# A change to a kernel

A Trainium2 kernel in Tile for eight cores. Each change is traced through the code before it is run; then its result is given, and at the end why.

## The inputs

From the reference program:

~~~python
kernel_name = 'mk_decoder_preln_d1_seqx_r4_139960'
~~~

The reference program's inputs, by name, type and shape, before any split over the cores:

~~~text
x: bfloat16 [8, 112, 512]
ctx_2048: bfloat16 [8, 375, 512]
L0_attn_W_K: bfloat16 [16, 128, 512]
L0_attn_W_Q: bfloat16 [16, 128, 512]
L0_attn_W_V: bfloat16 [16, 128, 512]
L0_attn_W_O: bfloat16 [512, 2048]
L0_xattn_Wq: bfloat16 [512, 512]
L0_xattn_Wk: bfloat16 [512, 512]
L0_xattn_Wv: bfloat16 [512, 512]
L0_ffn_gate_w: bfloat16 [8, 512]
L0_ffn_expert_gate: bfloat16 [8, 352, 512]
L0_ffn_expert_up: bfloat16 [8, 352, 512]
L0_ffn_expert_down: bfloat16 [8, 512, 352]
L0_ffn_shared_gate: bfloat16 [704, 512]
L0_ffn_shared_up: bfloat16 [704, 512]
L0_ffn_shared_down: bfloat16 [512, 704]
~~~

## The kernel

This version passes the check below. Parts that the changes do not touch are left out, as marked.

~~~python
from concourse import bass, mybir
from concourse.kernels.custom_comms.mesh import (
    tile_mesh_allgather_device,
    tile_mesh_alltoall_device,
)
from concourse.masks import make_identity
A = ("core_a", "core_b", "hbm")
BF = mybir.dt.bfloat16
F32 = mybir.dt.float32
U32 = mybir.dt.uint32
I32 = mybir.dt.int32
SEED = float(0x5F3759DF - 0x400000)
ACT = mybir.ActivationFunctionType
OP = mybir.AluOpType
AX = mybir.AxisListType
G8 = [list(range(8))]
PE_ = {mybir.EngineType.PE}
ALL3 = {mybir.EngineType.PE, mybir.EngineType.DVE, mybir.EngineType.Activation}
ALL4 = {mybir.EngineType.PE, mybir.EngineType.DVE, mybir.EngineType.Activation, mybir.EngineType.Pool}
T = 112
D = 512
M = 375
KT = 125
I = 352
CAP = 64
BOUND = 4.0
ISH = 88
NEG = -1.0e10 / 128.0**0.5
# ... lines 29 to 43 left out
def kernel(tc, ins, outs):
    nc = tc.nc
    V, S, P, TE = nc.vector, nc.scalar, nc.gpsimd, nc.tensor
    with tc.sbuf_pool(name="sb", bufs=1) as sb:
        def tl(shape, dt, name, tag=None, bufs=1):
            return sb.tile(shape, dt, name=name, tag=tag or name, bufs=bufs)
        n_ps = [0]
        cur = [None]
        def ptile(shape, dt, name, tag, bufs):
            n_ps[0] += 1
            return cur[0].tile(shape, dt, name=f"{name}_{n_ps[0]}", tag=tag, bufs=bufs)
        def pbk(shape, dt, name):
            return ptile(shape, dt, name, "bk", 8)
        n_st = [0]
        def st():
            n_st[0] += 1
            return f"s{n_st[0]}"
        n_ev = [0]
        def evac(out, in_, eng=None):
            if eng is None:
                eng = "v" if n_ev[0] % 2 == 0 else "s"
                n_ev[0] += 1
            if eng == "v":
                V.tensor_copy(out=out, in_=in_)
            else:
                S.copy(out=out, in_=in_)
        xb = tl([T, D], BF, "xb")
# ... lines 71 to 82 left out
        V.memset(wz[:].bitcast(F32), 0.0)
        mhalf = tl([T, 1], F32, "mhalf")
        P.memset(mhalf[:], -0.5)
        ident = tl([128, 128], BF, "ident")
        make_identity(nc, ident[:])
        mask = tl([T, T], BF, "mask")
        P.memset(mask[:], 0.0)
        P.affine_select(out=mask[:], in_=mask[:], compare_op=OP.is_ge, fill=NEG, base=0, pattern=[[-1, T]], channel_multiplier=1)
        warm = tl([128, 1], F32, "warm")
        P.memset(warm[:], 0.0)
# ... lines 93 to 98 left out
        def rsqrt(y, hx, tmp):
            return [
                lambda: V.tensor_scalar(out=y.bitcast(I32), in0=hx.bitcast(I32), scalar1=-0.5, scalar2=SEED, op0=OP.mult, op1=OP.add),
                lambda: V.tensor_tensor(out=tmp, in0=y, in1=y, op=OP.mult),
                lambda: V.tensor_tensor(out=tmp, in0=tmp, in1=hx, op=OP.mult),
                lambda: V.scalar_tensor_tensor(out=tmp, in0=tmp, scalar=5.0 / 3.0, in1=tmp, op0=OP.subtract, op1=OP.mult),
                lambda: V.scalar_tensor_tensor(out=y, in0=tmp, scalar=1.25, in1=y, op0=OP.add, op1=OP.mult),
            ]
        A2A, AG = {"rearrange": "R P S F -> S P R F"}, {"repeat": "R p f -> S p R f"}
        def exchange(outs, n, stream=None):
            return tc.collective(replica_groups=G8, shared_outs=outs, sems=n, stream=stream or st())
        def send(cc, i, out, in_, kind):
            cc.wait_inc(cc.sems[i], cc.remote_dma_broadcast_einops(out, in_, remote_sem=cc.sems[i], **kind), acquire=[out])
        def layernorm(src, name, st=None):
            if st is None:
                st = tl([T, 6], F32, f"st{name}")
                V.bn_stats(out=st[:], in_=src)
                st = st[:]
            mv = tl([T, 2], F32, f"mv{name}")
            V.bn_aggr(out=mv[:], in_=st)
            rs = tl([T, 2], F32, f"rs{name}")
            V.tensor_scalar_add(out=rs[:, 0:1], in0=mv[:, 1:2], scalar1=1e-5)
            P.tensor_tensor(out=rs[:, 1:2], in0=rs[:, 0:1], in1=mhalf[:], op=OP.pow)
            xn = tl([T, D], BF, f"xn{name}")
            V.tensor_scalar(out=xn[:], in0=src, scalar1=mv[:, 0:1], scalar2=rs[:, 1:2], op0=OP.subtract, op1=OP.mult)
            return xn, mv
        def transpose_tokens(xn, name):
            pt = pbk([128, 4, T], BF, f"pt{name}")
            for c in range(4):
                TE.transpose(pt[:, c, :], xn[:, c * 128:(c + 1) * 128], ident[0:T, 0:T])
            xt = tl([128, 4, T], BF, f"xt{name}")
            V.tensor_copy(out=xt[:], in_=pt[:])
            return xt
        with tc.psum_pool(name="ps1", bufs=1) as ps1:
            cur[0] = ps1
            with tc.manual_schedule(engines=ALL4):
                pw = pbk([128, 512], F32, "pwz")
                def warm_up(n, first=False, last=False):
                    for i in range(n):
                        TE.matmul(pw[:], lhsT=wz[:, 0:128], rhs=wz[:], start=first and i == 0, stop=last and i == n - 1)
# ... lines 139 to 147 left out
                def w_trans(i, eng):
                    pt = pbk([128, 4, 256], BF, "ptw")
                    for h in range(2):
                        for c in range(4):
                            TE.transpose(pt[:, c, h * 128:(h + 1) * 128], wqkv_n[i][:, h, c * 128:(c + 1) * 128], ident[:])
                    w = tl([128, 4, 256], BF, f"w{i}T")
                    evac(w[:], pt[:], eng)
                    wT.append(w)
                w_trans(0, "s")
                mvw = tl([64, 2], F32, "mvw")
                V.bn_aggr(out=mvw[:], in_=stw[:])
                V.tensor_scalar(out=xw_n[:, 0, :], in0=xw_n[:, 0, :], scalar1=mvw[:, 0:1], scalar2=None, op0=OP.subtract)
                w_trans(1, "v")
# ... lines 161 to 170 left out
                def late(t, first, src, gate):
                    P.tensor_copy(out=first, in_=gate)
                    nc.sync.dma_start(out=t, in_=src)
# ... lines 174 to 188 left out
                P.memset(tri[:], 1.0)
                P.affine_select(out=tri[:], in_=tri[:], compare_op=OP.is_ge, fill=0.0, base=0, pattern=[[1, T]], channel_multiplier=-1)
                iotas = tl([T, CAP], F32, "iotas")
                P.iota(iotas[:], pattern=[[1, CAP]], base=1, channel_multiplier=0, allow_small_or_imprecise_dtypes=True)
# ... lines 193 to 195 left out
                P.memset(nbound[:], -BOUND)
                iota8 = tl([T, 8], F32, "iota8")
                P.iota(iota8[:], pattern=[[1, 8]], base=0, channel_multiplier=0, allow_small_or_imprecise_dtypes=True)
                warm_up(3, last=True)
                qT = tl([128, 2, 8 * T], BF, "qT")
# ... lines 201 to 203 left out
                def a_qk(h):
                    for w, dst, sc in ((wT[0], qT, 128.0**-0.5), (wT[1], kT, None)):
                        for half in range(2):
# ... lines 207 to 215 left out
                            o = dst[:, h, half * 448:half * 448 + 448]
                            if sc is None:
                                evac(o, pp[:], "sv"[half])
                            elif half == 0:
                                S.mul(out=o, in_=pp[:], mul=sc)
                            else:
                                V.tensor_scalar_mul(out=o, in0=pp[:], scalar1=sc)
                def a_v():
                    for bp in range(4):
                        pp = pbk([T, 512], F32, "pv")
                        for j in range(2):
                            for c in range(4):
                                TE.matmul(pp[:, j * 256:j * 256 + 256], lhsT=xnTv[:, bp * 2 + j, c, :], rhs=wT[2][:, c, :], start=c == 0, stop=c == 3)
                        evac(vtok[:, bp * 2:bp * 2 + 2, :, 0:128], pp[:].rearrange("p (b h f) -> p b h f", b=2, h=2), "sv"[bp % 2])
                def sl(g, j):
                    a = (g % 2) * 4 + j
                    return slice(a * T, a * T + T)
                pes, zns = {}, {}
                rcs = tl([T, 16], F32, "rcs")
                def a_s2(g):
                    h = g // 2
                    pST = pbk([T, 4, T], F32, "pST")
                    for j in range(4):
                        TE.matmul(pST[:, j, :], lhsT=kT[:, h, sl(g, j)], rhs=qT[:, h, sl(g, j)], start=True, stop=False)
                        TE.matmul(pST[:, j, :], lhsT=mask[:], rhs=ident[0:T, 0:T], start=False, stop=True)
                    pe = tl([T, 4, T], BF, f"pe{g}", tag="pe", bufs=4)
                    S.activation(out=pe[:], in_=pST[:], func=ACT.Exp)
                    pes[g] = pe
                def a_s3(g):
# ... lines 245 to 247 left out
                    for u in range(2):
# ... lines 249 to 253 left out
                        if u == 0:
                            V.tensor_tensor(out=zn[:, 0:2, :], in0=pz[:, :, 0:128], in1=rc.unsqueeze(2).to_broadcast([T, 2, 128]), op=OP.mult)
                        else:
                            for i in range(2):
                                S.mul(out=zn[:, 2 + i, :], in_=pz[:, i, 0:128], mul=rc[:, i:i + 1])
                def a_s4(g):
                    h = g // 2
                    pt = pbk([128, 4, T], BF, "ptz")
                    for j in range(4):
                        TE.transpose(pt[:, j, :], zns[g][:, j, :], ident[0:T, 0:T])
                    evac(zT[:, h, (g % 2) * 4:(g % 2) * 4 + 4, :], pt[:], "sv"[g % 2])
# ... lines 265 to 283 left out
                mvg = tl([8, 2], F32, "mvg")
                V.bn_aggr(out=mvg[:], in_=stg[:])
                gw_c = tl([8, 2, D], BF, "gwc")
                V.tensor_scalar(out=gw_c[:, 0, :], in0=gw_n[:], scalar1=mvg[:, 0:1], scalar2=None, op0=OP.subtract)
# ... lines 288 to 299 left out
                def kv_mm(k, w):
                    pp = pbk([KT, 512], F32, "pkv")
                    for c in range(4):
                        TE.matmul(pp[:].rearrange("p (r j) -> p r j", r=8), lhsT=cT[:, c, k, :], rhs=xwTv[:, :, 1 + w, c, :], start=c == 0, stop=c == 3)
                    return pp[:].rearrange("p (h d t) -> p h d t", h=16, t=2)
                def kv_out(k, w, kv, eng):
                    hs = slice(16 * w, 16 * w + 16)
                    evac(kraw[:, k, hs], kv[:, :, :, 0], eng)
                    evac(vaug[:, k, hs, 0:16], kv[:, :, :, 1], eng)
                def kv_proj(k):
                    kv_out(k, 0, kv_mm(k, 0), "s")
                    kv_out(k, 1, kv_mm(k, 1), "v")
                def k_square(k):
                    S.activation(out=sqk[:, k], in_=kraw[:, k], func=ACT.Square)
                def k_sum(k):
                    V.tensor_reduce(out=ssk[:, k, :], in_=sqk[:, k], axis=AX.X, op=OP.add)
                def k_norm(o):
                    y, hx, tmp = rk[:, 0, o], sskf[:, o], rk[:, 1, o]
                    V.tensor_scalar(out=hx, in0=hx, scalar1=16e-6, scalar2=0.5 / 2.25, op0=OP.add, op1=OP.mult)
                    return rsqrt(y, hx, tmp)
                def k_scale(k, h0, h1, eng=P):
                    eng.tensor_tensor(out=kpad[:, k, h0:h1, 0:16], in0=kraw[:, k, h0:h1], in1=rk[:, 0, k * 32 + h0:k * 32 + h1].unsqueeze(2).to_broadcast([KT, h1 - h0, 16]), op=OP.mult)
                def k_trans(k, g0, g1, pt=None):
                    pt = pbk([128, 8, 128], BF, "ptk") if pt is None else pt
                    for g in range(g0, g1):
                        TE.transpose(pt[:, g, 0:KT], kpad[:, k, 4 * g:4 * g + 4, :].rearrange("p h d -> p (h d)"), ident[0:KT, 0:KT])
                    return pt
                def k_move(k, g0, g1, eng, pt):
                    evac(kTx[:, g0:g1, k * KT:(k + 1) * KT], pt[:, g0:g1, 0:KT], eng)
            with exchange([zr[:]], 2, "z") as cc:
                with tc.manual_schedule(engines=ALL4):
# ... lines 331 to 338 left out
                    ok = tl([T, 16], BF, "ok")
                    V.tensor_tensor(out=ok[:], in0=cl[:], in1=rcs[:], op=OP.is_equal)
                    kv = kv_mm(0, 1)
                    a_s4(0)
# ... lines 343 to 347 left out
                    nk = tl([1, 1], F32, "nk")
                    V.tensor_reduce(out=nk[:], in_=pk[:], axis=AX.X, op=OP.add)
                    sbad = tl([1, 1], I32, "sbad")
                    V.tensor_scalar(out=sbad[:], in0=nk[:], scalar1=16.0 * T, scalar2=None, op0=OP.not_equal)
# ... lines 352 to 375 left out
                    kv20 = kv_mm(2, 0)
                    po = [pbk([T, 256], F32, "po") for _ in range(2)]
                    for a in range(2):
                        TE.matmul(po[a][:], lhsT=ident[0:T, 0:T], rhs=xb[:, 256 * a:256 * a + 256], start=True, stop=False)
                sbad_v = nc.values_load(sbad[0:1, 0:1], min_val=0, max_val=1)
                with tc.If(sbad_v > 0):
                    with tc.For_i(0, 8) as b:
                        fv = tl([T, 1, 2, 129], BF, "sfv")
                        nc.sync.dma_start(out=fv[:], in_=vtok[:, bass.ds(b, 1), :, :])
                        for h in range(2):
# ... lines 386 to 393 left out
                            lm = tl([T, T], BF, f"slm{h}")
                            V.tensor_scalar(out=lm[:], in0=mask[:], scalar1=ng[:], scalar2=None, op0=OP.add)
                            TE.matmul(pST[:], lhsT=fk[:, 0, :], rhs=fq[:, 0, :], start=True, stop=False)
                            TE.matmul(pST[:], lhsT=lm[:], rhs=ident[0:T, 0:T], start=False, stop=True)
# ... lines 398 to 402 left out
                            fz = tl([T, 128], BF, f"sfz{h}")
                            V.tensor_scalar(out=fz[:], in0=pz[:, 0:128], scalar1=frc[:], scalar2=None, op0=OP.mult)
                            TE.transpose(pt[:], fz[:], ident[0:T, 0:T])
                            fzt = tl([128, 1, T], BF, f"szt{h}")
# ... lines 407 to 411 left out
            with tc.manual_schedule(engines=ALL4):
# ... lines 413 to 431 left out
                k_sum(1)
                V.tensor_reduce(out=ssk[:, 2, 0:16], in_=sqk[:, 2, 0:16], axis=AX.X, op=OP.add)
                for f in k_norm(slice(0, 80)):
                    f()
# ... lines 436 to 441 left out
                def out_proj(a, h):
                    for r in range(8):
                        TE.matmul(po[a][:], lhsT=zr[:, h, r, :], rhs=woTv[:, r, h, 256 * a:256 * a + 256], start=False, stop=h == 1 and r == 7)
                def x1_out(a):
                    ds_ = slice(256 * a, 256 * a + 256)
                    S.activation(out=x1b[:, ds_], in_=po[a][:], func=ACT.Identity, bias=nm1[:])
                    S.copy(out=x1[:, ds_], in_=po[a][:])
                def x1_trans(a):
                    pt = pbk([128, 2, T], BF, "pt2")
                    for c in range(2):
                        TE.transpose(pt[:, c, :], x1b[:, 256 * a + c * 128:256 * a + c * 128 + 128], ident[0:T, 0:T])
                    V.tensor_copy(out=xt2[:, 2 * a:2 * a + 2, :], in_=pt[:])
                    if a == 0:
                        k_scale(0, 0, 32, V)
                    V.bn_stats(out=st2[:, a, :], in_=x1b[:, 256 * a:256 * a + 256])
                def q_mm(u, cs):
                    for c in cs:
                        TE.matmul(pqb[u][:].rearrange("p (r j) -> p r j", r=4), lhsT=xt2[:, c, :], rhs=xwTv[:, 4 * u:4 * u + 4, 0, c, :], start=c == 0, stop=c == 3)
# ... lines 460 to 470 left out
                q_mm(0, (0, 1))
                q_mm(1, (0, 1))
                q_mm(0, (2, 3))
                q_mm(1, (2, 3))
                k_move(0, 0, 8, "s", pk0)
                mv2 = tl([T, 2], F32, "mv2")
                V.bn_aggr(out=mv2[:], in_=st2[:].rearrange("p a f -> p (a f)"))
                e2 = tl([T, 1], F32, "e2")
                V.tensor_scalar(out=e2[:], in0=mv2[:, 1:2], scalar1=1e-5, scalar2=8e-6 / 36.0, op0=OP.add, op1=OP.mult)
                pk1 = k_trans(1, 0, 8)
                pk2 = k_trans(2, 0, 4)
                kv = kv_mm(2, 1)
                sq = tl([T, 32, 16], F32, "sqq", tag="wKn")
                ssq = tl([T, 32], F32, "ssq")
                rq = tl([T, 32], F32, "rq")
                rqt = tl([T, 32], F32, "rqt")
                qTx = tl([128, 8, T], BF, "qTx")
                def q_sum(u):
                    hs = slice(16 * u, 16 * u + 16)
                    V.tensor_reduce(out=ssq[:, hs], in_=sq[:, hs], axis=AX.X, op=OP.add)
                def q_norm(u):
                    hs = slice(16 * u, 16 * u + 16)
                    V.tensor_scalar(out=ssq[:, hs], in0=ssq[:, hs], scalar1=0.5 / 36.0, scalar2=e2[:], op0=OP.mult, op1=OP.add)
                    for f in rsqrt(rq[:, hs], ssq[:, hs], rqt[:, hs]):
                        f()
                    V.tensor_tensor(out=qpad[:, hs, 0:16], in0=pqs[u], in1=rq[:, hs].unsqueeze(2).to_broadcast([T, 16, 16]), op=OP.mult)
                def q_trans(u, pt):
                    for g in range(4):
                        TE.transpose(pt[:, g, :], qpad[:, 16 * u + 4 * g:16 * u + 4 * g + 4, :].rearrange("p h d -> p (h d)"), ident[0:T, 0:T])
                    return pt
                def q_move(u, pt):
                    evac(qTx[:, 4 * u:4 * u + 4, :], pt[:], "v")
                for u in range(2):
                    S.activation(out=sq[:, 16 * u:16 * u + 16], in_=pqs[u], func=ACT.Square)
                q_sum(0)
                q_norm(0)
                ptq = q_trans(0, pbk([128, 4, T], BF, "ptq"))
                q_sum(1)
                q_move(0, ptq)
                q_norm(1)
                sdT = tl([ISH, 8, D], BF, "sdT")
                tile_mesh_allgather_device(tc, sdT[:], sd_s[:], "R p f -> S p R f", replica_groups=G8, stream="z")
                k_move(1, 0, 8, "s", pk1)
                k_move(2, 0, 4, "s", pk2)
                kv_out(2, 1, kv, "s")
                x1c = tl([T, D], F32, "x1c", tag="won")
                P.tensor_scalar(out=x1c[:], in0=x1[:], scalar1=mv1[:, 0:1], scalar2=None, op0=OP.subtract)
        with tc.psum_pool(name="ps2", bufs=1, reuse_waits="tile") as ps2:
            cur[0] = ps2
            x2 = tl([T, D], F32, "x2", tag="wVn")
            st3 = tl([T, 2, 6], F32, "st3")
            def x_probs(kt_, q, bias, pe, u):
                pST = ptile([KT, 2, 512], F32, "xST", "xs", 2)
                for k in range(3):
                    for i2 in range(2):
                        i = 2 * u + i2
                        TE.matmul(pST[:, i2, k * T:(k + 1) * T], lhsT=kt_[32 * i:32 * i + 32, k * KT:(k + 1) * KT], rhs=q[32 * i:32 * i + 32, :], start=True, stop=True, tile_position=(32 * i, 0))
                S.activation(out=pe[:, 2 * u:2 * u + 2].rearrange("p i k t -> p i (k t)"), in_=pST[:, :, 0:3 * T], func=ACT.Exp, bias=bias)
            def x_values(va, pe):
                po = ptile([128, T], F32, "po", "po", 1)
                for k in range(3):
                    for i in range(4):
                        TE.matmul(po[32 * i:32 * i + 32, :], lhsT=va[:, k, i, :], rhs=pe[:, i, k, :], start=k == 0, stop=k == 2, tile_position=(0, 32 * i))
                ob = tl([128, T], BF, f"xob{n_ps[0]}", tag="xob", bufs=2)
                V.tensor_copy(out=ob[:], in_=po[:])
                return ob
            PIECE = ((0, 6), (6, 8))
            x2b = tl([T, D], BF, "x2b")
            def x_finish(n, pt):
                g0, g1 = PIECE[n]
                nh = 4 * (g1 - g0)
                ds_ = slice(g0 * 64, g1 * 64)
                p = pt[:, g0:g1, :].rearrange("p g (i d) -> p (g i) d", i=4)
                rc = tl([T, 24], F32, f"xrc{n}")
                at = tl([T, 24, 16], F32, f"xat{n}")
                af = at[:, 0:nh, :].rearrange("p h d -> p (h d)")
                eng = P if n == 0 else V
                return [
                    lambda: V.reciprocal(out=rc[:, 0:nh], in_=p[:, :, 16]),
                    lambda: V.tensor_tensor(out=at[:, 0:nh, :], in0=p[:, :, 0:16], in1=rc[:, 0:nh].unsqueeze(2).to_broadcast([T, nh, 16]), op=OP.mult),
                    lambda: V.tensor_tensor(out=x2b[:, ds_], in0=x1c[:, ds_], in1=af, op=OP.add),
                    lambda: eng.tensor_tensor(out=x2[:, ds_], in0=x1[:, ds_], in1=af, op=OP.add),
                    lambda: V.bn_stats(out=st3[:, n, :], in_=x2[:, ds_]),
                ]
            def route(pt, cs, xtr, eng):
                for c in cs:
                    TE.transpose(pt[:, c - cs[0], :], x2b[:, c * 128:(c + 1) * 128], ident[0:T, 0:T])
                evac(xtr[:, cs[0]:cs[-1] + 1, :], pt[:, 0:len(cs), :], eng)
            def route_mm(pl, xtr, cs):
                for c in cs:
                    for u in range(2):
                        TE.matmul(pl[:], lhsT=xtr[:, c, :], rhs=gwT[:, c, u, :], start=c == 0 and u == 0, stop=c == 3 and u == 1)
            CH = ((0, 128), (128, 128), (256, 96))
            egT = tl([128, 2, 4, I], BF, "egT")
            def eg_trans(i, cp):
                pt = pbk([128, 2, 512], BF, "pte") if cur[0] is not ps2 else ptile([128, 2, 512], BF, "pte", "po", 1)
                for cc in range(2):
                    c = cp * 2 + cc
                    for m, (o, n) in enumerate(CH):
                        TE.transpose(pt[:, cc, o:o + n], eg_n[0:n, i, m, c * 128:(c + 1) * 128], ident[0:n, 0:n])
                return pt
            def eg_evac(i, cp, pt):
                evac(egT[:, i, cp * 2:cp * 2 + 2, :], pt[:, :, 0:I], "s")
            ptx = ptile([T, 8, 128], BF, "ptx", "ptx", 1)
            xtr = tl([128, 4, T], BF, "xtr")
            with tc.manual_schedule(engines=ALL3):
                pes, obs = [], []
                def x_trans(g):
                    TE.transpose(ptx[:, g, :], obs[g][:], ident[:])
                def x_check():
                    pc = ptile([1, 2], F32, "pc", "fil", 1)
                    TE.matmul(pc[:], lhsT=ones[:], rhs=chk2[:], start=True, stop=True)
                    V.tensor_reduce(out=nok[:], in_=pc[:], axis=AX.X, op=OP.add)
                    V.tensor_scalar(out=xbad[:], in0=nok[:], scalar1=256.0, scalar2=None, op0=OP.not_equal)
                chk = tl([128, 2], F32, "chk")
                chk2 = tl([128, 2], BF, "chk2")
                V.memset(chk[:], 0.0)
                def x_norms(i):
                    y, hx, tmp, o = ((rk[:, 0, :], sskf, rk[:, 1, :], chk[0:KT, 0:1]), (rq[:], ssq[:], rqt[:], chk[0:T, 1:2]))[i]
                    V.scalar_tensor_tensor(out=tmp, in0=y, scalar=4.5, in1=y, op0=OP.mult, op1=OP.mult)
                    V.tensor_tensor(out=tmp, in0=tmp, in1=hx, op=OP.mult)
                    V.tensor_reduce(out=o, in_=tmp, axis=AX.X, op=OP.max)
                nok = tl([1, 1], F32, "nok")
                xbad = tl([1, 1], I32, "xbad")
                V.tensor_tensor(out=sqk[:, 2, 16:32], in0=kraw[:, 2, 16:32], in1=kraw[:, 2, 16:32], op=OP.mult)
                V.tensor_reduce(out=ssk[:, 2, 16:32], in_=sqk[:, 2, 16:32], axis=AX.X, op=OP.add)
                for g in range(8):
                    pes.append(tl([KT, 4, 3, T], BF, f"xpe{g}", tag="xpe", bufs=3))
                    x_probs(kTx[:, g, :], qTx[:, g, :], nbound[:], pes[g], 0)
                    if g >= 2:
                        x_trans(g - 2)
                    if g == 2:
                        q_move(1, q_trans(1, ptile([128, 4, T], BF, "ptq", "fil", 1)))
                    if g == 3:
                        k_move(2, 4, 8, "v", k_trans(2, 4, 8, ptile([128, 8, 128], BF, "ptk", "fil", 1)))
                    if g == 7:
                        fin0 = x_finish(0, ptx)
                        fin0[0]()
                        fin0[1]()
                    x_probs(kTx[:, g, :], qTx[:, g, :], nbound[:], pes[g], 1)
                    if g >= 1:
                        obs.append(x_values(vaug[:, :, 4 * g - 4:4 * g, :], pes[g - 1]))
                    if g == 1:
                        for f in k_norm(slice(80, 96)):
                            f()
                        k_scale(2, 16, 32, V)
                    if g == 4:
                        x_norms(0)
                    if g == 5:
                        x_norms(1)
                        V.tensor_scalar(out=chk2[:], in0=chk[:], scalar1=1.02, scalar2=None, op0=OP.is_le)
                    if g == 6:
                        x_check()
                fin0[2]()
                fin0[3]()
                x_trans(6)
                obs.append(x_values(vaug[:, :, 28:32, :], pes[7]))
                fin1 = x_finish(1, ptx)
                route(ptile([128, 3, T], BF, "ptr", "fil", 1), (0, 1, 2), xtr, "s")
                x_trans(7)
                fin0[4]()
                for f in fin1[0:3]:
                    f()
                eg_evac(0, 0, eg_trans(0, 0))
                pl = ptile([T, 8], F32, "pl", "fil", 1)
                route_mm(pl, xtr, (0, 1, 2))
                route(ptile([128, 1, T], BF, "ptr", "po", 1), (3,), xtr, "v")
                fin1[3]()
                fin1[4]()
                route_mm(pl, xtr, (3,))
            xbad_v = nc.values_load(xbad[0:1, 0:1], min_val=0, max_val=1)
            with tc.If(xbad_v > 0):
                att = tl([T, 32, 16], F32, "att", tag="xnT")
                with tc.For_i(0, 8) as g:
                    fq = tl([128, 1, T], BF, "fq")
                    nc.sync.dma_start(out=fq[:], in_=qTx[:, bass.ds(g, 1), :])
                    fk = tl([128, 1, M], BF, "fk")
                    nc.sync.dma_start(out=fk[:], in_=kTx[:, bass.ds(g, 1), :])
                    fv = tl([KT, 3, 4, 32], BF, "fv")
                    nc.sync.dma_start(out=fv[:], in_=vaug[:, :, bass.ds(g * 4, 4), :])
                    fp = tl([T, 4, 32], BF, "fp")
                    nc.sync.dma_start(out=fp[:], in_=qpad[:, bass.ds(g * 4, 4), :])
                    for u in range(2):
                        pS = ptile([T, 2, 512], F32, "xS", "xs", 2)
                        for i2 in range(2):
                            i = u * 2 + i2
                            TE.matmul(pS[:, i2, 0:M], lhsT=fq[32 * i:32 * i + 32, 0, :], rhs=fk[32 * i:32 * i + 32, 0, :], start=True, stop=True, tile_position=(32 * i, 0))
                        V.tensor_reduce(out=fp[:, 2 * u:2 * u + 2, 16:17], in_=pS[:, :, 0:M], axis=AX.X, op=OP.max, negate=True)
                    pq2 = ptile([128, T], BF, "ptq2", "po", 1)
                    TE.transpose(pq2[:], fp[:].rearrange("p h d -> p (h d)"), ident[0:T, 0:T])
                    q2 = tl([128, T], BF, "q2")
                    S.copy(out=q2[:], in_=pq2[:])
                    pe = tl([KT, 4, 3, T], BF, "fpe", tag="xpe", bufs=3)
                    for u in range(2):
                        x_probs(fk[:, 0, :], q2, 0.0, pe, u)
                    pty = ptile([T, 4, 32], BF, "pty", "po", 1)
                    TE.transpose(pty[:].rearrange("p i d -> p (i d)"), x_values(fv[:], pe)[:], ident[:])
                    frc = tl([T, 4], F32, "frc")
                    V.reciprocal(out=frc[:], in_=pty[:, :, 16])
                    fa = tl([T, 4, 16], F32, "fa")
                    V.tensor_tensor(out=fa[:], in0=pty[:, :, 0:16], in1=frc[:].unsqueeze(2).to_broadcast([T, 4, 16]), op=OP.mult)
                    nc.sync.dma_start(out=att[:, bass.ds(g * 4, 4), :], in_=fa[:])
                V.tensor_tensor(out=x2[:], in0=x1[:], in1=att[:].rearrange("p h d -> p (h d)"), op=OP.add)
                V.tensor_tensor(out=x2b[:], in0=x1c[:], in1=att[:].rearrange("p h d -> p (h d)"), op=OP.add)
                for c in range(4):
                    route(ptile([128, 1, T], BF, "ptr", "po", 1), (c,), xtr, "v")
                route_mm(pl, xtr, range(4))
                for n, (g0, g1) in enumerate(PIECE):
                    V.bn_stats(out=st3[:, n, :], in_=x2[:, g0 * 64:g1 * 64])
            with tc.manual_schedule(engines=ALL3):
                m8 = tl([T, 8], F32, "m8")
                V.max(out=m8[:], in_=pl[:])
                mv3 = tl([T, 2], F32, "mv3")
                V.bn_aggr(out=mv3[:], in_=st3[:].rearrange("p a f -> p (a f)"))
                rs3 = tl([T, 2], F32, "rs3")
                V.tensor_scalar_add(out=rs3[:, 0:1], in0=mv3[:, 1:2], scalar1=1e-5)
                P.tensor_tensor(out=rs3[:, 1:2], in0=rs3[:, 0:1], in1=mhalf[:], op=OP.pow)
                i8 = tl([T, 8], U32, "i8")
                V.max_index(out=i8[:], in_max=m8[:], in_values=pl[:])
        with tc.psum_pool(name="ps3", bufs=1, reuse_waits="tile") as ps3:
            cur[0] = ps3
            with tc.manual_schedule(engines=ALL4):
                edT = tl([128, 3, D], BF, "edT")
                def ed_trans(m):
                    o, n = CH[m]
                    pt = pbk([128, D], BF, "pted")
                    for c in range(4):
                        TE.transpose(pt[0:n, c * 128:(c + 1) * 128], ed_n[:, c, o:o + n], ident[:])
                    return pt
                i8f = tl([T, 8], F32, "i8f")
                V.tensor_copy(out=i8f[:], in_=i8[:])
                hot0 = tl([T, 8], F32, "hot0")
                V.tensor_scalar(out=hot0[:], in0=iota8[:], scalar1=i8f[:, 0:1], scalar2=None, op0=OP.is_equal)
                sel = tl([T, 8], BF, "sel")
                V.scalar_tensor_tensor(out=sel[:], in0=iota8[:], scalar=i8f[:, 1:2], in1=hot0[:], op0=OP.is_equal, op1=OP.add)
                nmr = tl([T, 2], F32, "nmr")
                V.tensor_scalar(out=nmr[:, 0:1], in0=mv3[:, 0:1], scalar1=rs3[:, 1:2], scalar2=-1.0, op0=OP.mult, op1=OP.mult)
                xn3 = tl([T, D], BF, "xn3")
                xn3_act = lambda: S.activation(out=xn3[:], in_=x2[:], func=ACT.Identity, bias=nmr[:, 0:1], scale=rs3[:, 1:2])
                pe01 = eg_trans(0, 1)
                eg_evac(0, 1, pe01)
                pe10 = eg_trans(1, 0)
                xn3_act()
                eg_evac(1, 0, pe10)
                pw = pbk([128, 512], F32, "ppos")
                pp = pw[0:T, 0:8]
                pd0 = ed_trans(0)
                for _ in range(2):
                    TE.matmul(pw[:, 128:256], lhsT=wz[:, 0:128], rhs=wz[:, 0:128], start=True, stop=True)
                TE.matmul(pp, lhsT=tri[:], rhs=sel[:], start=True, stop=True)
                pe11 = eg_trans(1, 1)
                pd1 = ed_trans(1)
                pds = [pbk([128, 512], F32, "pd") for _ in range(4)]
                slot = tl([T, 8], F32, "slot")
                V.tensor_tensor(out=slot[:], in0=pp, in1=sel[:], op=OP.mult)
                put = tl([T, 8, CAP], BF, "put")
                V.tensor_tensor(out=put[:], in0=iotas[:].unsqueeze(1).to_broadcast([T, 8, CAP]), in1=slot[:].unsqueeze(2).to_broadcast([T, 8, CAP]), op=OP.is_equal)
                V.tensor_scalar(out=nmr[:, 1:2], in0=m8[:, 0:1], scalar1=rs3[:, 1:2], scalar2=-1.0, op0=OP.mult, op1=OP.mult)
                ex = tl([T, 8], F32, "ex")
                den = tl([T, 1], F32, "den")
                S.activation(out=ex[:], in_=m8[:], func=ACT.Exp, bias=nmr[:, 1:2], scale=rs3[:, 1:2], accum_out=den[:])
                hsh = tl([ISH, 8, T], BF, "hsh")
                shg = {}
                def shared_up(q, js):
                    if q not in shg:
                        shg[q] = [pbk([ISH, 448], F32, "psg") for _ in range(2)]
                    for j in js:
                        r = q * 4 + j
                        for w in range(2):
                            for c in range(4):
                                TE.matmul(shg[q][w][:, j * T:(j + 1) * T], lhsT=sgTv[:, r, c, w, :], rhs=xt3[:, c, :], start=c == 0, stop=c == 3)
                def shared_silu(q):
                    si = tl([ISH, 448], BF, f"ssi{q}")
                    S.activation(out=si[:], in_=shg[q][0][:], func=ACT.Silu)
                    return si
                def shared_mul(q, si):
                    V.tensor_tensor(out=hsh[:, q * 4:q * 4 + 4, :].rearrange("p r t -> p (r t)"), in0=shg[q][1][:], in1=si[:], op=OP.mult)
                xs = tl([128, 8, 4, CAP], BF, "xs", tag="zr")
                for c in range(4):
                    pd = pds[c]
                    TE.matmul(pd[:], lhsT=xn3[:, c * 128:(c + 1) * 128], rhs=put[:].rearrange("p e s -> p (e s)"), start=True, stop=True)
                    evac(xs[:, :, c, :], pd[:].rearrange("p (e s) -> p e s", e=8), "vsvs"[c])
                xt3 = transpose_tokens(xn3, "3")
                eg_evac(1, 1, pe11)
                evac(edT[:, 0, :], pd0[:], "v")
                evac(edT[:, 1, :], pd1[:], "s")
                evac(edT[0:96, 2, :], ed_trans(2)[0:96, :], "s")
                xr = tl([128, 8, 4 * CAP], BF, "xr", tag="zT")
                tile_mesh_alltoall_device(tc, xr[:], xs[:].rearrange("p e c s -> p e (c s)"), replica_groups=G8, stream=st())
                xrv = xr[:].rearrange("p r (c s) -> p r c s", c=4)
                rd = tl([T, 1], F32, "rd")
                V.reciprocal(out=rd[:], in_=den[:])
                pr = tl([T, 2], F32, "pr")
                V.tensor_scalar_mul(out=pr[:], in0=ex[:, 0:2], scalar1=rd[:])
                s2 = tl([T, 1], F32, "s2")
                V.tensor_scalar(out=s2[:], in0=pr[:, 0:1], scalar1=pr[:, 1:2], scalar2=1e-20, op0=OP.add, op1=OP.add)
                rs2 = tl([T, 1], F32, "rs2")
                V.reciprocal(out=rs2[:], in_=s2[:])
                wts = tl([T, 2], F32, "wts")
                V.tensor_scalar_mul(out=wts[:], in0=pr[:], scalar1=rs2[:])
                c0 = tl([T, 8], F32, "c0")
                V.tensor_scalar_mul(out=c0[:], in0=hot0[:], scalar1=wts[:, 0:1])
                c1 = tl([T, 8], F32, "c1")
                V.tensor_scalar(out=c1[:], in0=iota8[:], scalar1=i8f[:, 1:2], scalar2=wts[:, 1:2], op0=OP.is_equal, op1=OP.mult)
                cmb = tl([T, 8], F32, "cmb")
                V.tensor_tensor(out=cmb[:], in0=c0[:], in1=c1[:], op=OP.add)
                over = tl([T, 8], BF, "over")
                V.tensor_scalar(out=over[:], in0=slot[:], scalar1=float(CAP), scalar2=None, op0=OP.is_gt)
                wov = tl([T, 8], F32, "wov")
                V.tensor_tensor(out=wov[:], in0=cmb[:], in1=over[:], op=OP.mult)
                putw = tl([T, 8, 2, CAP], BF, "putw", tag="vtok")
                for u in range(2):
                    P.tensor_tensor(out=putw[:, :, u, :], in0=put[:], in1=cmb[:].unsqueeze(2).to_broadcast([T, 8, CAP]), op=OP.mult)
                shared_up(0, range(4))
                shared_mul(0, shared_silu(0))
                hT = tl([128, 3, 8 * CAP], BF, "hT", tag="cT")
                for m, (o, n) in enumerate(CH):
                    pg = [pbk([128, 512], F32, "peg") for w in range(2)]
                    for w in range(2):
                        for c in range(4):
                            TE.matmul(pg[w][0:n, :].rearrange("p (r s) -> p r s", r=8), lhsT=egT[:, w, c, o:o + n], rhs=xrv[:, :, c, :], start=c == 0, stop=c == 3)
                    si = tl([128, 512], BF, f"esi{m}", tag="esi", bufs=2)
                    S.activation(out=si[0:n, :], in_=pg[0][0:n, :], func=ACT.Silu)
                    V.tensor_tensor(out=hT[0:n, m, :], in0=pg[1][0:n, :], in1=si[0:n, :], op=OP.mult)
                    if m == 1:
                        pt = pbk([128, 8, T], BF, "ptw")
                        for e in range(8):
                            TE.transpose(pt[:, e, :], putw[:, e].rearrange("p u s -> p (u s)"), ident[0:T, 0:T])
                        gat = tl([128, 8, T], BF, "gat")
                        evac(gat[:], pt[:], "s")
                        po8 = pbk([1, 8], F32, "po8")
                        TE.matmul(po8[:], lhsT=ones[0:T, :], rhs=over[:], start=True, stop=True)
                        nov = tl([1, 1], F32, "nov")
                        V.tensor_reduce(out=nov[:], in_=po8[:], axis=AX.X, op=OP.add)
                        novi = tl([1, 1], I32, "novi")
                        V.tensor_scalar(out=novi[:], in0=nov[:], scalar1=0.5, scalar2=None, op0=OP.is_gt)
                        nove = tl([1, 16], I32, "nove")
                        V.tensor_scalar(out=nove[:, 0:8], in0=po8[:], scalar1=0.5, scalar2=None, op0=OP.is_gt)
                y = tl([128, 2, 8, 128], BF, "y", tag="qT")
                yr = tl([128, 2, 8, 128], BF, "yr", tag="kT")
                pys = [[pbk([128, 4, 128], F32, "py") for _ in range(2)] for _ in range(2)]
                def down(c, ms):
                    for m in ms:
                        o, n = CH[m]
                        for r in range(8):
                            for dh in range(2):
                                d0 = c * 256 + dh * 128
                                TE.matmul(pys[c][r // 4][64 * dh:64 * dh + 64, r % 4, :], lhsT=hT[0:n, m, r * CAP:(r + 1) * CAP], rhs=edT[0:n, m, d0:d0 + 128], start=m == 0 and r % 4 == 0, stop=m == 2 and r % 4 == 3, tile_position=(0, 64 * dh))
                def y_send(cc, c):
                    evac(y[:, c, 0:4, :], pys[c][0][:], "v")
                    evac(y[:, c, 4:8, :], pys[c][1][:], "s")
                    send(cc, c, yr[:, c], y[:, c], A2A)
                with exchange([yr[:]], 2) as cc:
                    down(0, (0, 1))
                    down(1, (0,))
                    down(0, (2,))
                    y_send(cc, 0)
                    down(1, (1, 2))
                    y_send(cc, 1)
                    shared_up(1, range(4))
                    shared_mul(1, shared_silu(1))
            nov_v = nc.values_load(novi[0:1, 0:1], min_val=0, max_val=1)
            with tc.If(nov_v > 0):
                wov2 = tl([T, 8], F32, "wov2")
                with tc.For_i(0, 8) as e:
                    nove_v = nc.values_load(nove[0:1, 0:1], min_val=0, max_val=1)
                    with tc.If(nove_v > 0):
                        fg_n = tl([128, 2, 3, D], BF, "fgn", tag="egn")
                        for i, k in enumerate(("gate", "up")):
                            w = ins[f"L0_ffn_expert_{k}"][bass.ds(e, 1), :, :]
                            nc.sync.dma_start(out=fg_n[:, i, 0:2, :], in_=w[:, 0:256, :].rearrange("e (c p) d -> p (e c) d", p=128))
                            nc.sync.dma_start(out=fg_n[0:96, i, 2, :], in_=w[:, 256:352, :].rearrange("e p d -> p (e d)"))
                        fd_n = tl([128, 4, I], BF, "fdn", tag="edn")
                        nc.sync.dma_start(out=fd_n[:], in_=ins["L0_ffn_expert_down"][bass.ds(e, 1), :, :].rearrange("e (c p) f -> p (e c) f", p=128))
                        fgT = tl([128, 2, 4, I], BF, "fgT", tag="egT")
# ... lines 846 to 860 left out
                        for m, (o, n) in enumerate(CH):
# ... lines 862 to 866 left out
                            S.activation(out=si[0:n, 0:T], in_=pg[0:n, 0, :], func=ACT.Silu)
                            V.tensor_tensor(out=fh[0:n, m, :], in0=pg[0:n, 1, :], in1=si[0:n, 0:T], op=OP.mult)
                        pf = pbk([T, D], F32, "pfd")
                        for m, (o, n) in enumerate(CH):
                            TE.matmul(pf[:], lhsT=fh[0:n, m, :], rhs=fdT[0:n, m, :], start=m == 0, stop=m == 2)
                        V.scalar_tensor_tensor(out=x2[:], in0=pf[:], scalar=wov[:, 0:1], in1=x2[:], op0=OP.mult, op1=OP.add)
                    V.tensor_copy(out=wov2[:, 0:7], in_=wov[:, 1:8])
                    V.tensor_copy(out=wov[:, 0:7], in_=wov2[:, 0:7])
# ... lines 875 to 879 left out
            with tc.manual_schedule(engines=PE_), exchange([fin[:]], 2) as cc:
                for c in range(2):
# ... lines 882 to 890 left out
                    for dh in range(2):
                        V.tensor_tensor(out=of[:, dh, :], in0=pf[dh][:], in1=x2v[:, c, dh], op=OP.add)
                    send(cc, c, fin[:, c], of[:].rearrange("p h j -> p (h j)"), AG)
                    nc.sync.dma_start(out=ov[:, :, c * 256:c * 256 + 256], in_=fin[:, c])
~~~

## The check

Each version is built for the chip and then run in the instruction-level simulator with its race detector on. The run must end, and the outputs must be finite and agree with the reference within bounds. A version can fail by a data race, a semaphore race, a deadlock, NaN or inf, wrong values, a read of memory that it has not written, or a refusal by the build. The simulator fills memory that was never written with NaN and refuses most reads of bytes that still belong to an earlier tile. Tile gives a tile its slot at its first write; tiles of one tag take their slots in the order in which the code first writes them, while other ready work may be reordered; a deadlock over slots is found when the kernel is built.

## Change 1, to the kernel above

~~~diff
--- before.py
+++ after.py
@@ -552,6 +552,14 @@
                     lambda: eng.tensor_tensor(out=x2[:, ds_], in0=x1[:, ds_], in1=af, op=OP.add),
                     lambda: V.bn_stats(out=st3[:, n, :], in_=x2[:, ds_]),
                 ]
+            mv3 = tl([T, 2], F32, "mv3")
+            rs3 = tl([T, 2], F32, "rs3")
+            nmr = tl([T, 2], F32, "nmr")
+            def ln3():
+                V.bn_aggr(out=mv3[:], in_=st3[:].rearrange("p a f -> p (a f)"))
+                V.tensor_scalar_add(out=rs3[:, 0:1], in0=mv3[:, 1:2], scalar1=1e-5)
+                P.tensor_tensor(out=rs3[:, 1:2], in0=rs3[:, 0:1], in1=mhalf[:], op=OP.pow)
+                P.tensor_scalar(out=nmr[:, 0:1], in0=mv3[:, 0:1], scalar1=rs3[:, 1:2], scalar2=-1.0, op0=OP.mult, op1=OP.mult)
             def route(pt, cs, xtr, eng):
                 for c in cs:
                     TE.transpose(pt[:, c - cs[0], :], x2b[:, c * 128:(c + 1) * 128], ident[0:T, 0:T])
@@ -563,7 +571,7 @@
             CH = ((0, 128), (128, 128), (256, 96))
             egT = tl([128, 2, 4, I], BF, "egT")
             def eg_trans(i, cp):
-                pt = pbk([128, 2, 512], BF, "pte") if cur[0] is not ps2 else ptile([128, 2, 512], BF, "pte", "po", 1)
+                pt = pbk([128, 2, 512], BF, "pte") if cur[0] is not ps2 else ptile([128, 2, 2, 512], BF, "pte", "xs", 2)[:, 0]
                 for cc in range(2):
                     c = cp * 2 + cc
                     for m, (o, n) in enumerate(CH):
@@ -637,6 +645,7 @@
                 route(ptile([128, 1, T], BF, "ptr", "po", 1), (3,), xtr, "v")
                 fin1[3]()
                 fin1[4]()
+                ln3()
                 route_mm(pl, xtr, (3,))
             xbad_v = nc.values_load(xbad[0:1, 0:1], min_val=0, max_val=1)
             with tc.If(xbad_v > 0):
@@ -677,16 +686,12 @@
                 route_mm(pl, xtr, range(4))
                 for n, (g0, g1) in enumerate(PIECE):
                     V.bn_stats(out=st3[:, n, :], in_=x2[:, g0 * 64:g1 * 64])
+                ln3()
             with tc.manual_schedule(engines=ALL3):
                 m8 = tl([T, 8], F32, "m8")
                 V.max(out=m8[:], in_=pl[:])
-                mv3 = tl([T, 2], F32, "mv3")
-                V.bn_aggr(out=mv3[:], in_=st3[:].rearrange("p a f -> p (a f)"))
-                rs3 = tl([T, 2], F32, "rs3")
-                V.tensor_scalar_add(out=rs3[:, 0:1], in0=mv3[:, 1:2], scalar1=1e-5)
-                P.tensor_tensor(out=rs3[:, 1:2], in0=rs3[:, 0:1], in1=mhalf[:], op=OP.pow)
-                i8 = tl([T, 8], U32, "i8")
-                V.max_index(out=i8[:], in_max=m8[:], in_values=pl[:])
+                sel = tl([T, 8], BF, "sel")
+                V.tensor_scalar(out=sel[:], in0=pl[:], scalar1=m8[:, 1:2], scalar2=None, op0=OP.is_ge)
         with tc.psum_pool(name="ps3", bufs=1, reuse_waits="tile") as ps3:
             cur[0] = ps3
             with tc.manual_schedule(engines=ALL4):
@@ -697,14 +702,6 @@
                     for c in range(4):
                         TE.transpose(pt[0:n, c * 128:(c + 1) * 128], ed_n[:, c, o:o + n], ident[:])
                     return pt
-                i8f = tl([T, 8], F32, "i8f")
-                V.tensor_copy(out=i8f[:], in_=i8[:])
-                hot0 = tl([T, 8], F32, "hot0")
-                V.tensor_scalar(out=hot0[:], in0=iota8[:], scalar1=i8f[:, 0:1], scalar2=None, op0=OP.is_equal)
-                sel = tl([T, 8], BF, "sel")
-                V.scalar_tensor_tensor(out=sel[:], in0=iota8[:], scalar=i8f[:, 1:2], in1=hot0[:], op0=OP.is_equal, op1=OP.add)
-                nmr = tl([T, 2], F32, "nmr")
-                V.tensor_scalar(out=nmr[:, 0:1], in0=mv3[:, 0:1], scalar1=rs3[:, 1:2], scalar2=-1.0, op0=OP.mult, op1=OP.mult)
                 xn3 = tl([T, D], BF, "xn3")
                 xn3_act = lambda: S.activation(out=xn3[:], in_=x2[:], func=ACT.Identity, bias=nmr[:, 0:1], scale=rs3[:, 1:2])
                 pe01 = eg_trans(0, 1)
@@ -725,6 +722,8 @@
                 V.tensor_tensor(out=slot[:], in0=pp, in1=sel[:], op=OP.mult)
                 put = tl([T, 8, CAP], BF, "put")
                 V.tensor_tensor(out=put[:], in0=iotas[:].unsqueeze(1).to_broadcast([T, 8, CAP]), in1=slot[:].unsqueeze(2).to_broadcast([T, 8, CAP]), op=OP.is_equal)
+                i8 = tl([T, 8], U32, "i8")
+                V.max_index(out=i8[:], in_max=m8[:], in_values=pl[:])
                 V.tensor_scalar(out=nmr[:, 1:2], in0=m8[:, 0:1], scalar1=rs3[:, 1:2], scalar2=-1.0, op0=OP.mult, op1=OP.mult)
                 ex = tl([T, 8], F32, "ex")
                 den = tl([T, 1], F32, "den")
@@ -758,6 +757,10 @@
                 xr = tl([128, 8, 4 * CAP], BF, "xr", tag="zT")
                 tile_mesh_alltoall_device(tc, xr[:], xs[:].rearrange("p e c s -> p e (c s)"), replica_groups=G8, stream=st())
                 xrv = xr[:].rearrange("p r (c s) -> p r c s", c=4)
+                i8f = tl([T, 8], F32, "i8f")
+                V.tensor_copy(out=i8f[:], in_=i8[:])
+                hot0 = tl([T, 8], F32, "hot0")
+                V.tensor_scalar(out=hot0[:], in0=iota8[:], scalar1=i8f[:, 0:1], scalar2=None, op0=OP.is_equal)
                 rd = tl([T, 1], F32, "rd")
                 V.reciprocal(out=rd[:], in_=den[:])
                 pr = tl([T, 2], F32, "pr")
~~~

### Trace

1. The diff, hunk by hunk.
- Hunk 1: tiles `mv3` and `rs3` move up within ps2 and `nmr` moves up into it; the new `ln3()` does bn_aggr, an add, a Pool pow and a Pool `tensor_scalar` into `nmr[:, 0:1]`.
- Hunk 2: inside ps2 the `pte` tile changes from tag "po" (1 slot) to tag "xs" (2 slots), shape [128, 2, 2, 512] BF, sliced `[:, 0]`.
- Hunk 3: `ln3()` after `fin1[4]()`.
- Hunk 4: `ln3()` at the end of the xbad `If`; the old mv3/rs3 block goes and `i8`/`max_index` leave ps2; `sel` becomes `pl >= m8[:, 1:2]`.
- Hunk 5: the old `i8f`, `hot0`, `sel` and `nmr` lines leave the head of ps3.
- Hunk 6: `V.max_index(out=i8[:], in_max=m8[:], in_values=pl[:])` now stands in ps3, after `put`.
- Hunk 7: `i8f` and `hot0` are formed after the all-to-all.

2. Statistics in `ln3`. `st3[:, 0, :]` is written by `fin0[4]()` and `st3[:, 1, :]` by `fin1[4]()`. The first `ln3()` follows both. In the `If`, the loop over PIECE rewrites both halves before the second `ln3()`. Pieces of 384 and 128 columns are the same as before, so mv3 has the same inputs.

3. Is the Pool `tensor_scalar` legal, and is it ordered after pow? All its operands, `mv3`, `rs3` and `nmr`, are SBUF tiles, so the Trainium skill's rule that GpSimd cannot access PSUM is not touched. A pointer scalar on Pool already occurs in `P.tensor_scalar(out=x1c[:], ... scalar1=mv1[:, 0:1]`. The Pool pow writes `rs3[:, 1:2]` and the next Pool instruction reads it on the same T=112 partitions, so each core reads only its own 16 partitions. The skill's stale-read warning concerns partitions written by a different core. The data dependence is also visible as one tile, `rs3`.

4. Readers of `nmr` and `rs3`. `xn3_act` reads `nmr[:, 0:1]` and `rs3[:, 1:2]`, both written in ps2 on either path. `nmr[:, 1:2]` is written by V in ps3 before the `ex` activation reads it. No column is read before its write.

5. The `pte` shape. [128, 2, 2, 512] in BF is 2*2*512*2 = 4096 bytes, two banks; `xST` [KT, 2, 512] F32 is also 4096 bytes. The tag keeps its size. `[:, 0]` leaves [128, 2, 512], one bank of 2048 bytes. Transposes reach columns up to 256+96 = 352 of 512, and `eg_evac` reads `pt[:, :, 0:I]` with I = 352. Every column read was written. Does returning a slice instead of the tile matter? `kv_mm` already returns only a rearranged view, which `kv_out` reads later.

6. Slots of "xs". The loop over g makes 16 `xST` tiles, alternating slots 0 and 1. `pte` is the 17th and takes slot 0, last held by g=7, u=0, whose Exp is read by `x_values(..., pes[7])` earlier in the code. The "po" sequence becomes `x_values(7)`, then `ptr` for chunk 3, both evacuated by V. In the `If`, `xS` follows `pte`, which S has evacuated. No circle here.

7. `sel`. `m8` holds the eight sorted values, so `pl >= m8[:, 1:2]` marks the first and second largest. The former line marked index 0 and index 1 from `max_index`. Without ties these agree, as 1.0 and 0.0 in BF. It has one PSUM input on VectorE and an SBUF pointer scalar, within the skill's limit of one PSUM tensor input. Values close.

8. Moved users of `i8`. `i8f` feeds `c1`, `hot0` feeds `c0`; both users come after the new place in hunk 7. `sel` no longer needs them. The order inside V is max_index, then the copy, then is_equal. Closed.

9. Who owns the bytes of `pl` when `max_index` reads them? The creation is `pl = ptile([T, 8], F32, "pl", "fil", 1)` with `cur[0]` = ps2. The block `with tc.psum_pool(name="ps2", ...)` ends before `with tc.psum_pool(name="ps3", bufs=1, reuse_waits="tile")`. The read `in_values=pl[:]` now lies inside ps3, after ps2 has given up its memory. Before the change the last reader, `max_index`, was inside ps2. `V.max(out=m8[:], in_=pl[:])` and the new `sel` still are.

10. Does ps3 take that bank? ps2 needs xs 2*2 = 4 banks, po 1, ptx 1, fil 1: 7 of 8. ps3 makes "bk" with 8 slots of one bank, so the whole of PSUM, and the bank of `pl` is in it. Tiles first written before `max_index` in code order are pte(0,1), pte(1,0), ppos, pted(0), pte(1,1), pted(1): six. `pds[0]` and `pds[1]` come next, both after `put`.

11. Could the late read still meet its old contents? If tags are laid out in order of first write (xs 0-3, po 4, ptx 5, fil 6), `pl` sits in bank 6, and the seventh tile, `pds[0]`, takes it only at the first `xs` matmul. That matmul follows `max_index` in the code, but it needs only `put` and `xn3`. The wait keeping it behind `max_index` must come from `pl`'s reader record, and that record gains this reader after the pool of `pl` closed. No printed line extends the life of `pl` beyond ps2.

12. Correction to step 11: the layout assumed there is not printed. If "fil" shares a bank with one of the first four of the six earlier tiles and reuse waits for the late reader, then max_index waits for `put`, `put` for `slot`, `slot` for `pp`, and `pp` stands behind those tiles on TensorE: a circle. If reuse does not wait, TensorE overwrites the logits first. Only a release that follows the late reader, with a bank among the last four, lets the read stand.

13. SBUF space: the same tiles with the same shapes, moved, each with its own tag. No growth.

14. Weighing. Hunks 1 to 5 and 7 close on the lines quoted. The one access without a closing line is `max_index` reading `pl` in ps3, through a handle whose pool has ended and whose bank ps3 owns. It is met on every run, independent of the xbad branch. The likeliest form is a refused read of released memory; a slot circle or an unordered overwrite by `pds[0]` ranks behind it. A pass remains possible if the release tracks the late reader and the bank is 6, as step 11 sketched. The forecast is a fault of memory ownership, held with moderate confidence.

Verdict before the run: it reads memory that it has not written, or goes out of bounds (chance of passing: 40 in 100).

### Result

The version deadlocked.

~~~text
concourse.bass_interp.DeadlockException: Deadlock detected!
Core 0, ins I-1355, BassTilePoolBoundary (release boundary of pool ps2) from kernel.py::518 deadlocked waiting for instruction I-1410, InstMaxIndex from kernel.py::726 to complete in instruction I-1355
Core 0, ins I-1355, BassTilePoolBoundary (release boundary of pool ps2) from kernel.py::518 deadlocked waiting for instruction I-2186, BassTileRelease from test.py::544 to start in instruction I-1355
Core 0, ins I-1356, BassTilePoolBoundary (alloc boundary of pool ps3) from kernel.py::695 deadlocked waiting for instruction I-1355, BassTilePoolBoundary (release boundary of pool ps2) from kernel.py::518 to start in instruction I-1356
Core 0, ins I-1364, InstMatmult from kernel.py::578 deadlocked waiting for instruction I-1356, BassTilePoolBoundary (alloc boundary of pool ps3) from kernel.py::695 to complete in instruction I-1364
Core 0, ins I-1365, InstMatmult from kernel.py::578 deadlocked waiting for instruction I-1356, BassTilePoolBoundary (alloc boundary of pool ps3) from kernel.py::695 to complete in instruction I-1365
Core 0, ins I-1365, InstMatmult from kernel.py::578 deadlocked waiting for instruction I-1364, InstMatmult from kernel.py::578 to start in instruction I-1365
Core 0, ins I-1366, InstMatmult from kernel.py::578 deadlocked waiting for instruction I-1365, InstMatmult from kernel.py::578 to start in instruction I-1366
Core 0, ins I-1366, InstMatmult from kernel.py::578 deadlocked waiting for instruction I-136
~~~

## Trying a fix

Step 9 found the read: I-1410, `max_index` of `pl` inside ps3. The release boundary I-1355 of ps2 waits for it, and ps3's alloc boundary I-1356 and TensorE's I-1364 wait for I-1355. The repair must end reads of `pl` within ps2; after `sel` keeps `sel` first.

~~~diff
--- before.py
+++ after.py
@@ -693,4 +693,6 @@
                 sel = tl([T, 8], BF, "sel")
                 V.tensor_scalar(out=sel[:], in0=pl[:], scalar1=m8[:, 1:2], scalar2=None, op0=OP.is_ge)
+                i8 = tl([T, 8], U32, "i8")
+                V.max_index(out=i8[:], in_max=m8[:], in_values=pl[:])
         with tc.psum_pool(name="ps3", bufs=1, reuse_waits="tile") as ps3:
             cur[0] = ps3
@@ -723,6 +725,4 @@
                 put = tl([T, 8, CAP], BF, "put")
                 V.tensor_tensor(out=put[:], in0=iotas[:].unsqueeze(1).to_broadcast([T, 8, CAP]), in1=slot[:].unsqueeze(2).to_broadcast([T, 8, CAP]), op=OP.is_equal)
-                i8 = tl([T, 8], U32, "i8")
-                V.max_index(out=i8[:], in_max=m8[:], in_values=pl[:])
                 V.tensor_scalar(out=nmr[:, 1:2], in0=m8[:, 0:1], scalar1=rs3[:, 1:2], scalar2=-1.0, op0=OP.mult, op1=OP.mult)
                 ex = tl([T, 8], F32, "ex")
~~~

All three readers of `pl` then stand in ps2, so its release needs nothing from ps3. `i8` keeps its shape and stays in SBUF until the late copy into `i8f`, so no space is added. The early `ln3`, the "xs" slot for `pte` and the new `sel` remain untested because the deadlock came first; their orders and sizes close in the printed code. A hidden second fault is possible but unlikely. Chance of passing: 88 in 100.

The patched version passed the check.

The run confirms that ending the reads of `pl` in ps2 breaks the cycle; the patched version was not run on a chip. It cures the fault and gives up the late place of `max_index` after `put`. The cause merges two waits: I-1364 is "waiting for instruction I-1356", not for I-1355. Its "must" is also unproven: a place in ps3 ahead of all work that waits for a ps3 tile was not tried.

## Why change 1 failed

The deciding rule comes from the message: a pool's release waits for every reader of its tiles, even one that the code places after the pool's block, and the first tiles of a next pool that takes its banks, as ps3 does, wait for that release. `reuse_waits="tile"` did not avoid it here. Before the change, `max_index` stood beside `V.max` in ps2, so the release needed no ps3 work. After it, the chain of step 12 closes whichever bank `pl` holds.

On a chip. The build stops while the instructions are being ordered, so no program exists and nothing reaches a chip.

The trace in hindsight. Step 9 is false where it says "after ps2 has given up its memory". It treats the end of the `with` block as the release and never checked whether a later reader delays it. Step 11 builds on this with "No printed line extends the life of `pl` beyond ps2"; the message shows the reader itself holding the release boundary.

Step 12 then wrote the true chain, but made it depend on which bank "fil" shares. The boundary in the message holds the first ps3 work, whichever bank it takes. Step 14 ranked "a slot circle" behind a refused read, and kept a pass possible through bank 6.

With that boundary known, the printed order shows the circle: `eg_trans(0, 1)` is TensorE's first work in ps3 and precedes the `tri` matmul, and `max_index` stands behind `put` in a manually scheduled block. The recounts in steps 5 and 6 hold. So do the bank counts and the six tiles of step 10, but its list is not in order of first write: `ed_trans(0)` writes its tile before the `wz` matmuls write `ppos`.

To carry over. When a read of a PSUM tile moves past the end of its pool, treat the pool's release as waiting for that read, and check whether the read itself depends on any tile of the next pool, or stands on its engine behind work that does, as `max_index` stands behind `put`.
